# A change to a kernel

A Trainium2 kernel in Tile. Each change is traced through the code before it is run; then its result is given, and at the end why.

## The inputs

From the reference program:

~~~python
kernel_name = 'mk_adj_resnorm_d2_adj_64_15752b'
def setup_inputs(seed: int = 0):
    np.random.seed(seed)
    _w = jnp.asarray
    def _rec_inputs():
        import jax
        import jax.numpy as jnp
        _gk = jax.random.key(seed)
        x = -0.0005207 + 1.001 * jax.random.normal(jax.random.fold_in(_gk, 1), (16, 1024, 64), jnp.float32)
        _w = (1.0 + jnp.arange(1024, dtype=jnp.float32)) ** -0.5
        _w = _w / _w.mean()
        _pij = jnp.clip(0.015625 * _w[:, None] * _w[None, :], 0.0, 1.0)
        _a = jax.random.uniform(jax.random.fold_in(_gk, 2), (1024, 1024)) < _pij
        _a = jnp.logical_or(_a, jnp.swapaxes(_a, -1, -2))
        _a = jnp.logical_or(_a, jnp.eye(1024, dtype=bool))
        _af = _a.astype(jnp.float32)
        _af = _af * jax.random.uniform(jax.random.fold_in(_gk, 3), (1024, 1024), jnp.float32, 0.05, 1)
        adj = _af
        return x, adj
    x, adj = _rec_inputs()
    def _L0_gnn_setup():
        import jax, jax.numpy as jnp
        import numpy as np
        B, N, C_IN, C_OUT = (16, 2048, 64, 64)
        key = jax.random.key(seed)
        ks = jax.random.split(key, 7)
        scale = 1.0 / np.sqrt(C_IN)
        return {'x': jax.random.normal(ks[0], (B, N, C_IN), dtype=jnp.float32), 'adj': jax.random.uniform(ks[1], (N, N), dtype=jnp.float32), 'Wq': jax.random.normal(ks[2], (C_OUT, C_IN), dtype=jnp.float32) * scale, 'bq': jax.random.normal(ks[3], (C_OUT,), dtype=jnp.float32) * scale, 'Wk': jax.random.normal(ks[4], (C_OUT, C_IN), dtype=jnp.float32) * scale, 'bk': jax.random.normal(ks[5], (C_OUT,), dtype=jnp.float32) * scale, 'Wv': jax.random.normal(ks[6], (C_OUT, C_IN), dtype=jnp.float32) * scale}
    _L0_gnn_all = _L0_gnn_setup()
    _L0_gnn_in = {k: v for k, v in _L0_gnn_all.items() if k in ('Wq', 'bq', 'Wk', 'bk', 'Wv', )}
    del _L0_gnn_all
    def _L1_gnn_setup():
        import jax, jax.numpy as jnp
        import numpy as np
        B, N, IN_SIZE, K, OUT = (32, 2048, 64, 2, 64)
        NUM_MATRICES = 2 * K + 1
        key = jax.random.key(seed)
        k1, k2, k3, k4 = jax.random.split(key, 4)
        inputs_and_state = jax.random.normal(k1, (B, N, IN_SIZE), dtype=jnp.float32)
        support0 = jax.random.uniform(k2, (N, N), dtype=jnp.float32) / N
        support1 = jax.random.uniform(k3, (N, N), dtype=jnp.float32) / N
        fan_in, fan_out = (IN_SIZE * NUM_MATRICES, OUT)
        std = 1.414 * np.sqrt(2.0 / (fan_in + fan_out))
        weight = jax.random.normal(k4, (fan_in, fan_out), dtype=jnp.float32) * std
        bias = jnp.zeros((OUT,), dtype=jnp.float32)
        return {'inputs_and_state': inputs_and_state, 'support0': support0, 'support1': support1, 'weight': weight, 'bias': bias}
    _L1_gnn_all = _L1_gnn_setup()
    _L1_gnn_in = {k: v for k, v in _L1_gnn_all.items() if k in ('weight', 'bias', )}
    del _L1_gnn_all
    return {
        "x": x,
        "adj": adj,
        "L0_gnn_Wq": _L0_gnn_in["Wq"],
        "L0_gnn_bq": _L0_gnn_in["bq"],
        "L0_gnn_Wk": _L0_gnn_in["Wk"],
        "L0_gnn_bk": _L0_gnn_in["bk"],
        "L0_gnn_Wv": _L0_gnn_in["Wv"],
        "L1_gnn_weight": _L1_gnn_in["weight"],
        "L1_gnn_bias": _L1_gnn_in["bias"],
    }
~~~

## The kernel

This version passes the check below. Parts that the changes do not touch are left out, as marked.

~~~python
from contextlib import ExitStack
import concourse.bass as bass
import concourse.tile as tile
from concourse import mybir
from concourse.bass import ts
from concourse.masks import make_identity
from concourse._compat import with_exitstack
FP = mybir.dt.float32
AF = mybir.ActivationFunctionType
ALU = mybir.AluOpType
AX = mybir.AxisListType
@with_exitstack
def gnn_kernel(
    ctx: ExitStack,
    tc: tile.TileContext,
    x: bass.AP,
    adjT: bass.AP,
    wqT: bass.AP,
    bq: bass.AP,
    wkT: bass.AP,
    bk: bass.AP,
    wvT: bass.AP,
# ... lines 23 to 25 left out
):
    nc = tc.nc
    N, B, C = out.shape
    P = 128
    K8 = N // P
    NP = B // 2
    HP = NP // 2
    H = 512
    G = 16
    EPS = 1e-5
    WARM = 7
    assert 2 * C == P and N == 2 * H and B * C == 2 * H and 2 * K8 == G and B == G
    const = ctx.enter_context(tc.tile_pool(name="const", bufs=1))
    big = ctx.enter_context(tc.tile_pool(name="big", bufs=1))
    small = ctx.enter_context(tc.tile_pool(name="small", bufs=4))
    att = ctx.enter_context(tc.tile_pool(name="att", bufs=2))
    psum = ExitStack()
    pf, pacc, psc = (
        to.enter_context(tc.tile_pool(name=name, bufs=bufs, space=bass.MemoryType.PSUM))
        for to, name, bufs in ((ctx, "pf", 2), (ctx, "pacc", 1), (psum, "psc", 2))
    )
    dram = ctx.enter_context(tc.tile_pool(name="dram", bufs=2, space=bass.MemoryType.DRAM))
    ctx.enter_context(tc.manual_schedule())
    half = [slice(j * C, (j + 1) * C) for j in range(2)]
    def f_tile(name):
        return pf.tile([P, H], FP, tag="f", name=name)
    def sc_tile(name):
        return psc.tile([P, N], FP, tag="sc", name=name)
    xs = big.tile([P, NP, K8, P], FP, tag="xs", name="xs")
    aT = big.tile([P, K8, N], FP, tag="aT", name="aT")
    g2 = const.tile([P, P], FP, tag="g2", name="g2")
    nc.vector.memset(g2, 0.0)
    early = att.tile([P, N], FP, tag="oT", name="early", bufs=1)
    wqk = early[0:C, 0:128].rearrange("p (s c) -> p s c", s=2)
    w1s = early[:, 256:576].rearrange("p (s c) -> p s c", s=5)
    wv2 = const.tile([P, P], FP, tag="wv2", name="wv2")
    nc.vector.memset(wv2, 0.0)
    bks = const.tile([C, 1], FP, tag="bks", name="bks")
    b1r = const.tile([1, C], FP, tag="b1r", name="b1r")
    a_in = adjT.rearrange("(k p) i -> p k i", p=P)
    x_in = x.rearrange("p q k b c -> p q k (b c)")
    def load_x(pairs, ks):
        nc.sync.dma_start(xs[:, pairs, ks], x_in[:, pairs, ks])
    def load_a(ks, r):
        nc.sync.dma_start(aT[:, ks, ts(r, H)], a_in[:, ks, ts(r, H)])
    first = slice(0, 2)
# ... lines 72 to 91 left out
    for _ in range(WARM):
        nc.tensor.matmul(idle[:, 0:P], g2, g2, start=True, stop=True)
    ident = const.tile([P, P], FP, tag="ident", name="ident")
    make_identity(nc, ident)
    expo = const.tile([P, G], FP, tag="expo", name="expo")
    nc.vector.memset(expo, -0.5)
    ones = const.tile([1, P], FP, tag="ones", name="ones")
    nc.vector.memset(ones, 1.0)
    def centred(w):
        rows, n, _ = w.shape
        s = small.tile([P, n], FP, tag="cs", name="cs")
        nc.vector.tensor_reduce(s[0:rows], w, AX.X, ALU.add)
        nc.vector.scalar_tensor_tensor(
            w, s[0:rows, :, None].to_broadcast([rows, n, C]), -1.0 / C, w, op0=ALU.mult, op1=ALU.add
        )
    w3 = const.tile([P, 3, C], FP, tag="w3", name="w3")
    w24 = const.tile([P, C], FP, tag="w24", name="w24")
    def value_weights():
        for j in range(2):
            centred(wv2[half[j], None, half[j]])
    def mix_weights():
        nc.vector.tensor_add(w24, w1s[:, 2], w1s[:, 4])
        nc.vector.tensor_scalar(w3[:, 0], w24, 2.0, None, op0=ALU.mult)
        nc.vector.tensor_add(w3[:, 1], w1s[:, 1], w1s[:, 3])
        nc.vector.tensor_sub(w3[:, 2], w1s[:, 0], w24)
        for j in range(2):
            nc.vector.tensor_add(w3[half[j], 2], w3[half[j], 2], ident[half[j], half[j]])
        centred(w3)
    UY = big.tile([P, K8, 2 * H], FP, tag="uy", name="UY")
    XB = big.tile([P, K8, 2 * H], FP, tag="xb", name="XB")
    K4 = K8 // 2
    Q = H // 2
    S = big.tile([P, 3, K4, H], FP, tag="s", name="S")
    def a_block(r, c):
        return aT[:, K4 * c : K4 * (c + 1), H * r : H * (r + 1)]
    SIDE = {
        1: a_block(0, 0), 2: a_block(0, 1), 3: S[:, 2], 4: a_block(1, 1),
        5: S[:, 0], 6: S[:, 1], 7: a_block(1, 0),
    }
    def sums_of_adj(*which):
        for n in which:
            out, x, y, op = {
                3: (SIDE[7], SIDE[1], SIDE[7], ALU.subtract),
                2: (SIDE[6], SIDE[4], SIDE[7], ALU.subtract),
                1: (SIDE[5], SIDE[6], SIDE[1], ALU.add),
                4: (SIDE[3], SIDE[2], SIDE[6], ALU.subtract),
            }[n]
            nc.vector.tensor_tensor(out, x, y, op)
    def quarter(big_tile, h, r, c):
        t = big_tile[:, K4 * r : K4 * (r + 1), h * H + c * Q : h * H + (c + 1) * Q]
        return t.rearrange("p k (q f) -> p q k f", q=2)
    def x_quarter(h, r, c):
        q = HP * h + 2 * c
        return xs[:, q : q + 2, K4 * r : K4 * (r + 1)]
    def into(big_tile, h):
        def d(r, c, group):
            i = K4 * r + group[0]
            t = big_tile[:, i : i + len(group), h * H + c * Q : h * H + (c + 1) * Q]
            return t.rearrange("p g (q f) -> p g q f", q=2)
        return d
    def into_x(h):
        def d(r, c, group):
            q, i = HP * h + 2 * c, K4 * r + group[0]
            return xs[:, q : q + 2, i : i + len(group)].rearrange("p q g f -> p g q f")
        return d
    def place(t):
        return t.rearrange("p (k q f) -> p q k f", k=K4, q=2)
    FIRST = {
        1: "u=", 2: "00=", 4: "10=", 6: "10+p u+p", 7: "10+p 11=", 5: "11+p u+p", 3: "01=",
    }
    SECOND = {
        1: "u=", 2: "00=", 6: "u+p", 7: "10= 11=", 4: "10+p", 5: "11+p u+p", 3: "01=",
    }
    THIRD = {
# ... lines 166 to 168 left out
    class Hop:
        def __init__(self, b, d, t, u, todo):
            self.b, self.d, self.u, self.todo = b, d, u, todo
            self.side = {1: b(0, 0), 2: b(1, 0), 3: b(1, 1), 4: t[3], 5: t[0], 6: t[1], 7: t[2]}
        def sums(self, *which):
            b, s = self.b, self.side
            for n in which:
                out, x, y = {
                    1: (s[5], b(0, 1), b(0, 0)), 2: (s[6], b(1, 1), s[5]),
                    3: (s[7], s[6], b(0, 0)), 4: (s[4], b(1, 0), s[6]),
                }[n]
                nc.vector.tensor_tensor(out, x, y, ALU.subtract)
        def unit(self, po, n, i, k, split, start):
            for t in range(2 if split else 1):
                w = C if split else P
                j = i * P + t * w
                nc.tensor.matmul(
                    po[t * w : (t + 1) * w], SIDE[n][:, k, j : j + w], self.side[n][:, :, k, :],
                    start=start, stop=True, skip_group_check=True,
                )
        def product(self, po, n, group, split, first=True):
            for g, i in enumerate(group):
                for k in range(K4):
                    self.unit(po[:, ts(g, Q)], n, i, k, split, first and g % 2 == 0 and k == 0)
        def evict(self, po, n, group, copy=nc.vector.tensor_copy):
            po = po[:, 0 : len(group) * Q].rearrange("p (g q f) -> p g q f", q=2, f=P)
            u = self.u[:, group[0] : group[-1] + 1].rearrange("p g (q f) -> p g q f", q=2)
            for op in self.todo[n].split():
                if op == "u=":
                    copy(u, po)
                elif op == "u+p":
                    nc.vector.tensor_tensor(u, po, u, ALU.add)
                else:
                    d = self.d(int(op[0]), int(op[1]), group)
                    x, y = {"=": (po, u), "+p": (po, d), "+u": (u, d)}[op[2:]]
                    nc.vector.tensor_tensor(d, x, y, ALU.add)
    A4 = P // 32
    XT, GT, ACC, PU, OT, SQ, RSTD, X0T, XM = ({} for _ in range(9))
    def by_block(t):
        return t.rearrange("c (k a n) -> c a k n", k=K8, a=A4)
    def by_place(t):
        return t.rearrange("c (a k n) -> c a k n", k=K8, a=A4)
    def rows(p):
        return xs[:, p].rearrange("p k (b c) -> p (k b) c", b=2)
    def xT(p):
        if p not in XT:
            XT[p] = att.tile([P, N], FP, tag="xT", name="xT")
        return XT[p]
    def first_xT(b):
        pt = f_tile("pt")
        for k in range(4):
            nc.tensor.transpose(pt[:, ts(k, P)], xs[:, 0, 4 * b + k], ident)
        return lambda: nc.scalar.activation(
            by_place(xT(0))[:, :, 4 * b : 4 * b + 4],
            pt.rearrange("c (k a n) -> c a k n", k=4, a=A4), AF.Copy,
        )
    def transposed(p, dst):
        t = att.tile([P, N], FP, tag="t", name="blocks", bufs=1)
        nc.vector.transpose(
            t.rearrange("p (b k n) -> p k b n", b=A4, k=K8),
            xs[:, p].rearrange("p k (b n) -> p k b n", b=A4),
        )
        d = dram.tile([P, N], FP, tag="d", name="d")
        nc.sync.dma_start(d, t)
        for b in range(A4):
            nc.sync.dma_start(
                dst[32 * b : 32 * b + 32].rearrange("c (a w) -> c a w", a=A4),
                d.rearrange("(a c) (b w) -> b c a w", a=A4, b=A4)[b],
            )
    def project(p):
        GT[p] = att.tile([P, N], FP, tag="GT", name="GT")
        pq = [f_tile(f"pq{j}") for j in range(2)]
        for b in range(2):
            for j in range(2):
                nc.tensor.matmul(
                    pq[j][half[b]], g2[half[j], half[j]], xT(p)[half[j], ts(b, H)],
                    start=True, stop=True,
                )
        def evict():
            for j in range(2):
                for b in range(2):
                    g = by_block(GT[p])[half[j], 2 * b : 2 * b + 2]
                    q = pq[j][half[b]].rearrange("c (a k n) -> c a k n", a=2, k=K8)
                    if j == 0:
                        nc.vector.tensor_scalar(g, q, gb[half[b]], None, op0=ALU.add)
                    else:
                        nc.scalar.activation(g, q, AF.Identity, bias=gb[half[b]])
        return evict
    def means(p):
        XM[p] = small.tile([P, G], FP, tag="xm", name="xm", bufs=NP)
        nc.vector.tensor_reduce(XM[p], rows(p), AX.X, ALU.add)
        nc.vector.tensor_scalar(XM[p], XM[p], 1.0 / C, None, op0=ALU.mult)
    def centre(p):
        nc.vector.tensor_tensor(
            rows(p), rows(p), XM[p][:, :, None].to_broadcast([P, G, C]), ALU.subtract
        )
    def scores(p, m):
        sc = [sc_tile(f"sc{j}") for j in range(2)]
        for h in range(2):
            for j in range(2):
                nc.tensor.matmul(
                    sc[j][:, ts(h, H)], GT[p][half[j], ts(m, P)], xT(p)[half[j], ts(h, H)],
                    start=True, stop=True,
                )
        return sc
    def exps(p, m, sc):
        sm = small.tile([P, 2], FP, tag="es", name="es")
        es = []
        for j in range(2):
            nm = small.tile([P, 1], FP, tag="nm", name="nm")
            nc.vector.tensor_reduce(nm, sc[j], AX.X, ALU.max, negate=True)
            e = att.tile([P, N], FP, tag="e", name="e", bufs=4)
            nc.scalar.activation(e, sc[j], AF.Exp, bias=nm, accum_out=sm[:, j : j + 1])
            es.append(e)
        PU[p, m] = (es, sm)
    def scaled(p, m):
        es, sm = PU[p, m]
        ri = small.tile([P, 2], FP, tag="ri", name="ri")
        nc.vector.reciprocal(ri, sm)
        us = small.tile([P, 2, C], FP, tag="us", name="us")
        nc.vector.tensor_tensor(
            us, UY[:, m, ts(p, P)].rearrange("p (j c) -> p j c", j=2),
            ri[:, :, None].to_broadcast([P, 2, C]), ALU.mult,
        )
        PU[p, m] = (es, us)
    def weighted(p, m):
        if m == 0:
            ACC[p] = pacc.tile([P, N], FP, tag="acc", name="acc")
        es, us = PU.pop((p, m))
        for h in range(2):
            for j in range(2):
                nc.tensor.matmul(
                    ACC[p][half[j], ts(h, H)], us[:, j], es[j][:, ts(h, H)],
                    start=(m == 0), stop=(m == K8 - 1),
                )
    def attended(p):
        OT[p] = att.tile([P, N], FP, tag="oT", name="oT", bufs=1)
        nc.scalar.activation(by_block(OT[p]), by_place(ACC.pop(p)), AF.Copy)
    def values(p, po=None):
        po = po or [f_tile(f"po{j}") for j in range(2)]
        for k in range(K8):
            for t in range(2):
                for j in range(2):
                    n = k * P + t * C
                    nc.tensor.matmul(
                        po[j][half[t], ts(k, C)], OT[p][half[j], n : n + C], wv2[half[j], half[j]],
                        start=True, stop=True,
                    )
        def add(j):
            r = xs[:, p, :, half[j]]
            nc.vector.tensor_add(r, po[j].rearrange("p (k c) -> p k c", c=C), r)
        return [lambda j=j: add(j) for j in range(2)]
    def inv_std(sq, n):
        var = small.tile([P, n], FP, tag="var", name="var")
        rows_ = var.rearrange("p (s r) -> p s r", s=sq.shape[1]) if len(sq.shape) == 4 else var
        nc.vector.tensor_reduce(rows_, sq, AX.X, ALU.add)
        nc.vector.tensor_scalar(var, var, EPS, None, op0=ALU.add)
        rstd = small.tile([P, n], FP, tag="rstd", name="rstd", bufs=8)
        nc.gpsimd.tensor_tensor(rstd, var, expo[:, 0:n], ALU.pow)
        return rstd
    def squared(p):
        SQ[p] = att.tile([P, G, C], FP, tag="t", name="sq", bufs=1)
        nc.scalar.activation(SQ[p], rows(p), AF.Square, scale=C**-0.5)
    def spread(p):
        RSTD[p] = inv_std(SQ.pop(p), G)
    def normed(p):
        rstd = RSTD.pop(p)[:, :, None].to_broadcast([P, G, C])
        nc.vector.tensor_tensor(rows(p), rows(p), rstd, ALU.mult)
    def x0T(p):
        X0T[p] = att.tile([P, N], FP, tag="oT", name="x0T", bufs=1)
        transposed(p, X0T[p])
    def x0T_in_order(p):
        t = att.tile([P, N], FP, tag="o", name="x0T_k", bufs=1)
        nc.scalar.activation(by_block(t), by_place(X0T[p]), AF.Copy)
        X0T[p] = t
    def mix(p, kk, pm=None):
        pm = pm or [f_tile(f"pm{j}") for j in range(2)]
        pm = [t.rearrange("p (s k c) -> p s k c", s=4, k=2) for t in pm]
        for k in range(2):
            for j in range(2):
                nc.tensor.matmul(
                    pm[j][:, 0:3, k], X0T[p][half[j], ts(kk + k, P)], w3[half[j]],
                    start=True, stop=True,
                )
        def part(dst, j):
            return dst[:, kk : kk + 2, p * P + j * C : p * P + (j + 1) * C]
        def by_scalar():
            for j in range(2):
                nc.scalar.activation(part(UY, j), pm[j][:, 0], AF.Copy)
                nc.scalar.activation(part(XB, j), pm[j][:, 1], AF.Copy)
        def by_vector():
            for j in range(2):
                nc.vector.tensor_tensor(
                    xs[:, p, kk : kk + 2, half[j]], pm[j][:, 2],
                    bias[:, None, :].to_broadcast([P, 2, C]), ALU.add,
                )
        return by_scalar, by_vector
    u = att.tile([P, K4, Q], FP, tag="u", name="u", bufs=1)
    ONE = [(i,) for i in range(K4)]
    ALL = tuple(range(K4))
    t = [quarter(XB, 0, r, c) for r, c in ((0, 1), (0, 0), (1, 0), (1, 1))]
    hop_0 = Hop(lambda r, c: x_quarter(0, r, c), into(UY, 0), t, u, FIRST)
    t = [quarter(XB, 1, r, c) for r in range(2) for c in range(2)]
    hop_1 = Hop(lambda r, c: x_quarter(1, r, c), into(UY, 1), t, u, SECOND)
    def stream(n, places):
        for k in range(K4):
            for i in range(K4):
                hop_0.unit(places[i], n, i, k, False, k == 0 and i % 2 == 0)
# ... lines 377 to 398 left out
    gb = const.tile([P, 1], FP, tag="gb", name="gb")
    nc.vector.tensor_copy(gb, pg[:, C : C + 1])
    bias = const.tile([P, C], FP, tag="bias", name="bias")
    nc.vector.tensor_copy(bias, pg[:, P : P + C])
    hop_0.evict(pu[1], 2, ALL)
    sums_of_adj(3)
    pv = pacc.tile([P, N], FP, tag="acc", name="pv")
    hop_0.product(pv, 4, (0, 1), False)
    project(0)()
    sums_of_adj(2)
    hop_0.product(pv[:, H:], 4, (2, 3), False)
    hop_0.evict(pv, 4, ALL)
    sc = scores(0, 0)
    exps(0, 0, sc)
    y = [[quarter(UY, 0, r, c) for c in range(2)] for r in range(2)]
    hop_z = Hop(lambda r, c: y[r][c], into(XB, 0), (y[0][1], y[1][1], y[0][0], y[1][0]), u, THIRD)
    runs = []
    for hop, orders in (
        (hop_0, (((6, 7), ONE), ((5, 3), ONE))),
        (hop_1, (((1, 2), ONE), ((6, 7, 4), ONE), ((5, 3), ONE))),
        (hop_z, (((1, 2), ONE), ((5, 3), ONE), ((6, 7, 4), ONE))),
    ):
        runs += [(hop, n, g) for order, groups in orders for g in groups for n in order]
    more = {(0, 1), (0, 3), (HP + 1, 3), (HP + 2, 3), (NP - 1, 2), (NP - 1, 3)}
    ahead, behind_all = {}, {
        (0, 0): [lambda: transposed(1, xT(1))], (0, 3): [value_weights], (0, 4): [mix_weights],
        (1, 0): [lambda: hop_1.sums(1)], (1, 5): [lambda: hop_1.sums(2)],
        (2, 0): [lambda: hop_1.sums(4)],
        (HP + 2, 5): [lambda: hop_z.sums(2)], (HP + 2, 6): [lambda: hop_z.sums(3)],
        (HP + 2, 7): [lambda: hop_z.sums(4)],
    }
    ahead.update({
        (0, 1): [lambda: sums_of_adj(1)], (0, 2): [lambda: sums_of_adj(4)],
        (2, 0): [lambda: hop_1.sums(3)], (HP + 1, 4): [lambda: hop_z.sums(1)],
    })
    def later(step, do, p):
        behind_all.setdefault(step, []).append(lambda: do(p))
    for p in range(NP):
        later((p, 4 if p else 5), means, p)
        later((p, 6) if p != HP + 2 else (p + 1, 0), centre, p)
        if p + 1 < NP:
            later((p + 1, 1), spread, p)
            later((p + 1, 2), normed, p)
            later((p + 1, 3), x0T, p)
        if p + 2 < NP:
            later((p, 7), lambda p: transposed(p, xT(p)), p + 2)
    mix_of = {(p, m): (p - 1, 2 * (m - 5)) for p in range(1, NP) for m in (5, 6, 7)}
    mix_of.update({(p, 1): (p - 2, K8 - 2) for p in range(2, NP)})
    for m in (6, 7):
        del mix_of[NP - 1, m]
    def run():
        hop, n, group = runs.pop(0)
        po = f_tile(f"p{n}")
        hop.product(po, n, group, True)
        return lambda: hop.evict(po, n, group)
    late, late_too = [run() for _ in range(2)], []
    for p in range(NP):
        q = p - 1
        for m in range(K8):
            nxt = (p, m + 1) if m + 1 < K8 else (p + 1, 0)
            if nxt[0] < NP:
                sc = scores(*nxt)
            scaled(p, m)
            for evict in late:
                evict()
            late = []
            for do in ahead.get((p, m), ()):
                do()
            if m == 1 and p:
                squared(q)
            if m == 5 and p:
                x0T_in_order(q)
            behind = late_too + [run()]
            late_too = []
            weighted(p, m)
            if nxt[0] < NP:
                exps(*nxt, sc)
            for evict in behind:
                evict()
            for do in behind_all.get((p, m), ()):
                do()
            if m == K8 - 1:
                attended(p)
            if (p, m) in more:
                (late_too if m == 1 else late).append(run())
            if m == 0 and p:
                late += values(q)
            if m == 2 and p + 1 < NP:
                late.append(project(p + 1))
            if (p, m) in mix_of:
                late += mix(*mix_of[p, m])
    assert not runs
    for evict in late:
        evict()
    STEPS = (1, 2, 7, 5, 6, 4, 3)
    CHAIN = {6: 1, 3: 5, 4: 7}
    TO = {1: ("00",), 2: ("00",), 5: ("11",), 6: ("01", "10", "11"), 7: ("11",), 3: ("01",), 4: ("10",)}
    FRESH = {(1, "00"), (7, "11"), (6, "01"), (6, "10")}
    q = NP - 1
    for_pool, for_vector = [], []
    def behind(pool=2, vector=1):
        for _ in range(min(vector, len(for_vector))):
            for_vector.pop(0)()
        for _ in range(min(pool, len(for_pool))):
            for_pool.pop(0)()
    def product(po, a, b, start):
        for g in range(2):
            for k in range(a.shape[1]):
                nc.tensor.matmul(
                    po[:, ts(g, b.shape[1] * P)], a[:, k, ts(g, P)], b[:, :, k, :],
                    start=start and g == 0 and k == 0, stop=True, skip_group_check=True,
                )
    def step(po, n, a, b, d, fresh=False, to=TO):
        product(po, a, b, n not in CHAIN)
        n_q = b.shape[1]
        src = po[:, 0 : 2 * n_q * P].rearrange("p (g q f) -> p g q f", q=n_q, f=P)
        for to in to[n]:
# ... lines 516 to 522 left out
    hop_z = Hop(lambda r, c: y1[r][c], None, t, None, None)
    d_z = into(XB, 1)
    held = {}
    TO_Z = {**TO, 5: ("11", "01"), 7: ("11", "10")}
    def z_step(n, g, **kw):
        step(
            held[CHAIN.get(n, n), g], n, SIDE[n][:, :, ts(g, 2 * P)], hop_z.side[n],
            lambda r, c: d_z(r, c, (2 * g, 2 * g + 1)), to=TO_Z,
        )
        behind(**kw)
    def z_block(r, c):
        return XB[:, K4 * r : K4 * (r + 1), ts(c, H)]
    T_F = [UY[:, K4 * r : K4 * (r + 1), ts(c, H)] for r in range(2) for c in range(2)]
    B_F = {
# ... lines 537 to 539 left out
    def sum_of_z(n, k):
        x, y = {
            1: (z_block(0, 1), z_block(0, 0)), 2: (z_block(1, 1), T_F[0]),
            3: (T_F[1], z_block(0, 0)), 4: (z_block(1, 0), T_F[1]),
        }[n]
        x, y, o = (t[:, 2 * k : 2 * k + 2] for t in (x, y, T_F[n - 1]))
        nc.vector.tensor_tensor(o, x, y, ALU.subtract)
    def tiles(*tags):
        return [
            att.tile([P, N], FP, tag=tag, name=f"in_{tag}", bufs={"e": 4, "xT": 2, "GT": 2}.get(tag, 1))
            for tag in tags
        ]
    def blocks_of(t, n):
        return [
            t_[:, ts(j, 2 * n)].rearrange("p (k f) -> p k f", k=2)
            for t_ in t for j in range(N // (2 * n))
        ]
    class Inner:
        def __init__(self, n, b, sa, tb):
            a = {(r, c): SIDE[n][:, 2 * c : 2 * c + 2, ts(r, Q)] for r in range(2) for c in range(2)}
            b = {(r, c): b(r, c) for r in range(2) for c in range(2)}
            self.a = {1: a[0, 0], 2: a[0, 1], 3: sa[3], 4: a[1, 1], 5: sa[0], 6: sa[1], 7: sa[2]}
            self.b = {1: b[0, 0], 2: b[1, 0], 3: b[1, 1], 4: tb[3], 5: tb[0], 6: tb[1], 7: tb[2]}
            sub, add = ALU.subtract, ALU.add
            self.of_a = (
                (sa[2], a[0, 0], a[1, 0], sub), (sa[1], a[1, 1], sa[2], sub),
                (sa[0], sa[1], a[0, 0], add), (sa[3], a[0, 1], sa[1], sub),
            )
            self.of_b = (
                (tb[0], b[0, 1], b[0, 0], sub), (tb[1], b[1, 1], tb[0], sub),
                (tb[2], tb[1], b[0, 0], sub), (tb[3], b[1, 0], tb[1], sub),
            )
        @staticmethod
        def sums(which, engine=nc.gpsimd):
            return [lambda x=x: engine.tensor_tensor(*x) for x in which]
        def step(self, n, four_banks, d, fresh=False):
            i = {1: 0, 2: 1, 7: 2, 5: 3}[CHAIN.get(n, n)]
            b = self.b[n].rearrange("p k (q f) -> p q k f", f=P)
            step(four_banks[i], n, self.a[n], b, d, fresh)
    def of_full(n, tags):
        t = tiles(*tags)
        return Inner(
            n, lambda r, c: B_F[n][:, 2 * r : 2 * r + 2, ts(c, Q)],
            blocks_of(t[:2], Q), blocks_of(t[2:], Q),
        )
    def of_z(n, sa, tb):
        return Inner(n, lambda r, c: hop_z.side[n][:, c, 2 * r : 2 * r + 2], sa, tb)
    def in_z(r, c):
        def d(r_, c_):
            k, f = K4 * r + 2 * r_, H + Q * c + P * c_
            return XB[:, k : k + 2, f : f + P].rearrange("p g (q f) -> p g q f", q=1)
        return d
    def own(c):
        t = [att.tile([P, 2, K4, P], FP, tag="e", name=f"own{c}", bufs=4) for c in range(2)]
        return t, lambda r, c: t[c][:, :, 2 * r : 2 * r + 2].rearrange("p q g f -> p g q f")
    def in_x(r, c):
        def d(r_, c_):
            p, k = HP * c + 2 * c_, K4 * r + 2 * r_
            return xs[:, p : p + 2, k : k + 2].rearrange("p q g f -> p g q f")
        return d
    def added(t, r, c):
        def do(j):
            p = HP * c + 2 * j
            nc.gpsimd.dma_start(xs[:, p : p + 2, K4 * r : K4 * (r + 1)], t[j], accum_op=ALU.add)
        return [lambda j=j: do(j) for j in range(2)]
    count = [0]
    class Norm:
        def __init__(self, k, nk, p, n, fast=True):
            self.k, self.nk, self.p, self.n, self.fast = k, nk, p, n, fast
        def square(self):
# ... lines 610 to 617 left out
        def variance(self):
            self.rstd = inv_std(self.sq, self.nk * 2 * self.n)
# ... lines 620 to 637 left out
    W = SIDE[1].rearrange("p k (q f) -> p k q f", f=P)
    def d_w(r, c):
        return W[:, 2 * r : 2 * r + 2, 2 * c : 2 * c + 2]
    def add_w(c, i):
        x_ = xs[:, HP * c : HP * (c + 1), K4 + i : K4 + i + 2]
        w_ = W[:, i : i + 2].rearrange("p k q f -> p q k f")
        nc.vector.tensor_tensor(x_, w_, x_, ALU.add)
    psum.close()
    pw = ctx.enter_context(tc.tile_pool(name="pw", bufs=4, space=bass.MemoryType.PSUM))
    w = [pw.tile([P, H], FP, tag="w", name=f"w{i}") for i in range(4)]
    wide = pacc.tile([P, N], FP, tag="acc", name="wide")
    held.update({
        (1, 0): wide[:, 0:H], (1, 1): wide[:, H:], (2, 0): w[0], (2, 1): w[3],
        (5, 0): w[1], (5, 1): w[0], (7, 0): w[3], (7, 1): w[2],
    })
    X, Y = ("xT", "xT", "GT", "GT"), ("o", "t", "oT", "u")
    one = of_full(1, X)
    (a3, a2, a1, a4), of_b = one.of_a, one.of_b
    for_vector += one.sums((a3, *of_b[:3], a2, a1, of_b[3], a4), nc.vector)
    for evict in mix(q - 1, 2):
        evict()
    z_step(2, 0, vector=2)
    for evict in values(q, w[1:3]):
        evict()
    squared(q)
    z_step(1, 0, vector=2)
    for evict in mix(q - 1, K8 - 4):
        evict()
    spread(q)
    z_step(2, 1, vector=2)
    for evict in mix(q - 1, K8 - 2):
        evict()
    normed(q)
    x0T(q)
    for do in for_vector:
        do()
    for_vector.clear()
    U, d_u = own(0)
    for i, n in enumerate(STEPS):
        one.step(n, w, d_u, True)
        behind()
        if i == 4:
            x0T_in_order(q)
    for kk, banks in (0, None), (2, (w[1], w[0])):
        for evict in mix(q, kk, banks):
            evict()
    hop_z.sums(1)
    V, d_v = own(1)
    t = [v.rearrange("p q k f -> p (q k f)") for v in V]
    z3 = of_z(
        3, blocks_of(t, Q),
        [SIDE[1][:, k, 0:Q].rearrange("p (k f) -> p k f", k=2) for k in range(K4)],
    )
    t = tiles(*X[:3])
    z4 = of_z(4, blocks_of(t[:2], Q), blocks_of(t[2:], P))
    for do in added(U, 0, 0) + z3.sums(z3.of_a) + z4.sums(z4.of_a):
        do()
    z_step(1, 1)
    for evict in mix(q, K8 - 4):
        evict()
    z_step(5, 0)
    for evict in mix(q, K8 - 2):
        evict()
    hop_z.sums(2)
    z_step(5, 1)
    hop_z.sums(3, 4)
    two = of_full(2, Y)
    for do in (
        z3.sums(z3.of_b) + z4.sums(z4.of_b) + two.sums(two.of_a) + two.sums(two.of_b)
    ):
        do()
# ... lines 709 to 711 left out
    turn = [f_tile(f"w{i}") for i in (4, 5)] + [w[i] for i in (1, 0, 3, 2)]
    def next_banks(n):
        b = turn[:n]
        turn[:] = turn[n:] + b
        return b
# ... lines 717 to 760 left out
        po = next_banks(1)[0][:, 0 : cols.stop - cols.start]
# ... lines 762 to 770 left out
    late = [Norm(k, 2, HP, HP, fast) for k, fast in ((4, False), (6, False), (0, True), (2, True))]
# ... lines 772 to 774 left out
    for do in added(U, 1, 0):
# ... lines 776 to 805 left out
_OUTS = [((1024, 16, 64), "float32")]
def kernel(**inputs):
# ... lines 808 to 826 left out
    arrays, args = {}, []
    for name, v in laid.items():
        v = _np.ascontiguousarray(v)
        arrays[f"in_{name}_dram"] = v
        args.append(nc.dram_tensor(f"in_{name}_dram", v.shape, _mybir.dt.from_np(v.dtype), kind="ExternalInput").ap())
    for i, (shape, dtype) in enumerate(_OUTS):
        dt = _mybir.dt.from_np(_np.dtype(dtype))
        args.append(nc.dram_tensor(f"out_{i}_dram", shape, dt, kind="ExternalOutput").ap())
# ... lines 835 to 840 left out
~~~

## The check

Each version is built for the chip and then run in the instruction-level simulator with its race detector on. The run must end, and the outputs must be finite and agree with the reference within bounds. A version can fail by a data race, a semaphore race, a deadlock, NaN or inf, wrong values, a read of memory that it has not written, or a refusal by the build. The simulator fills memory that was never written with NaN and refuses most reads of bytes that still belong to an earlier tile. Tile gives a tile its slot at its first write; tiles of one tag take their slots in the order in which the code first writes them, while other ready work may be reordered; a deadlock over slots is found when the kernel is built.

## Change 1, to the kernel above

~~~diff
--- before.py
+++ after.py
@@ -42,13 +42,17 @@
     psum = ExitStack()
     pf, pacc, psc = (
         to.enter_context(tc.tile_pool(name=name, bufs=bufs, space=bass.MemoryType.PSUM))
-        for to, name, bufs in ((ctx, "pf", 2), (ctx, "pacc", 1), (psum, "psc", 2))
+        for to, name, bufs in ((ctx, "pf", 1), (ctx, "pacc", 1), (psum, "psc", 2))
     )
     dram = ctx.enter_context(tc.tile_pool(name="dram", bufs=2, space=bass.MemoryType.DRAM))
     ctx.enter_context(tc.manual_schedule())
     half = [slice(j * C, (j + 1) * C) for j in range(2)]
-    def f_tile(name):
-        return pf.tile([P, H], FP, tag="f", name=name)
+    f_last = [1]
+    def f_tile(name, other=False):
+        n = 1 - f_last[0]
+        if not other:
+            f_last[0] = n
+        return pf.tile([P, H], FP, tag=f"f{n}", name=name)
     def sc_tile(name):
         return psc.tile([P, N], FP, tag="sc", name=name)
     xs = big.tile([P, NP, K8, P], FP, tag="xs", name="xs")
@@ -186,6 +190,17 @@
                     po[t * w : (t + 1) * w], SIDE[n][:, k, j : j + w], self.side[n][:, :, k, :],
                     start=start, stop=True, skip_group_check=True,
                 )
+        def quadrants(self, po, n, i, t, ks):
+            for k in ks:
+                last = [
+                    nc.tensor.matmul(
+                        po[half[c]], SIDE[n][half[t], k, i * P + c * C : i * P + (c + 1) * C],
+                        self.side[n][half[t], :, k, :],
+                        start=t == 0 and k == 0, stop=True, skip_group_check=True,
+                    )
+                    for c in range(2)
+                ]
+            return last
         def product(self, po, n, group, split, first=True):
             for g, i in enumerate(group):
                 for k in range(K4):
@@ -235,25 +250,27 @@
                 dst[32 * b : 32 * b + 32].rearrange("c (a w) -> c a w", a=A4),
                 d.rearrange("(a c) (b w) -> b c a w", a=A4, b=A4)[b],
             )
-    def project(p):
-        GT[p] = att.tile([P, N], FP, tag="GT", name="GT")
-        pq = [f_tile(f"pq{j}") for j in range(2)]
+    def project(p, j, pq):
+        if j == 0:
+            GT[p] = att.tile([P, N], FP, tag="GT", name="GT")
         for b in range(2):
-            for j in range(2):
-                nc.tensor.matmul(
-                    pq[j][half[b]], g2[half[j], half[j]], xT(p)[half[j], ts(b, H)],
-                    start=True, stop=True,
-                )
-        def evict():
-            for j in range(2):
-                for b in range(2):
-                    g = by_block(GT[p])[half[j], 2 * b : 2 * b + 2]
-                    q = pq[j][half[b]].rearrange("c (a k n) -> c a k n", a=2, k=K8)
-                    if j == 0:
-                        nc.vector.tensor_scalar(g, q, gb[half[b]], None, op0=ALU.add)
-                    else:
-                        nc.scalar.activation(g, q, AF.Identity, bias=gb[half[b]])
-        return evict
+            nc.tensor.matmul(
+                pq[half[b]], g2[half[j], half[j]], xT(p)[half[j], ts(b, H)], start=True, stop=True
+            )
+        def by_scalar():
+            for b in range(2):
+                put(nc.scalar, b)
+        def by_vector():
+            for b in range(2):
+                put(nc.vector, b)
+        def put(engine, b):
+            g = by_block(GT[p])[half[j], 2 * b : 2 * b + 2]
+            q = pq[half[b]].rearrange("c (a k n) -> c a k n", a=2, k=K8)
+            if engine is nc.vector:
+                nc.vector.tensor_scalar(g, q, gb[half[b]], None, op0=ALU.add)
+            else:
+                nc.scalar.activation(g, q, AF.Identity, bias=gb[half[b]])
+        return (None, by_vector) if j == 0 else (by_scalar, None)
     def means(p):
         XM[p] = small.tile([P, G], FP, tag="xm", name="xm", bufs=NP)
         nc.vector.tensor_reduce(XM[p], rows(p), AX.X, ALU.add)
@@ -262,25 +279,23 @@
         nc.vector.tensor_tensor(
             rows(p), rows(p), XM[p][:, :, None].to_broadcast([P, G, C]), ALU.subtract
         )
-    def scores(p, m):
-        sc = [sc_tile(f"sc{j}") for j in range(2)]
-        for h in range(2):
-            for j in range(2):
-                nc.tensor.matmul(
-                    sc[j][:, ts(h, H)], GT[p][half[j], ts(m, P)], xT(p)[half[j], ts(h, H)],
-                    start=True, stop=True,
-                )
-        return sc
-    def exps(p, m, sc):
-        sm = small.tile([P, 2], FP, tag="es", name="es")
-        es = []
-        for j in range(2):
-            nm = small.tile([P, 1], FP, tag="nm", name="nm")
-            nc.vector.tensor_reduce(nm, sc[j], AX.X, ALU.max, negate=True)
-            e = att.tile([P, N], FP, tag="e", name="e", bufs=4)
-            nc.scalar.activation(e, sc[j], AF.Exp, bias=nm, accum_out=sm[:, j : j + 1])
-            es.append(e)
-        PU[p, m] = (es, sm)
+    def scores(sc, p, m, j, h):
+        return [
+            nc.tensor.matmul(
+                sc[half[c], ts(h, H)], GT[p][half[j], m * P + c * C : m * P + (c + 1) * C],
+                xT(p)[half[j], ts(h, H)], start=True, stop=True,
+            )
+            for c in range(2)
+        ]
+    def exps(p, m, j, sc):
+        if j == 0:
+            PU[p, m] = ([], small.tile([P, 2], FP, tag="es", name="es"))
+        es, sm = PU[p, m]
+        nm = small.tile([P, 1], FP, tag="nm", name="nm")
+        nc.vector.tensor_reduce(nm, sc, AX.X, ALU.max, negate=True)
+        e = att.tile([P, N], FP, tag="e", name="e", bufs=4)
+        nc.scalar.activation(e, sc, AF.Exp, bias=nm, accum_out=sm[:, j : j + 1])
+        es.append(e)
     def scaled(p, m):
         es, sm = PU[p, m]
         ri = small.tile([P, 2], FP, tag="ri", name="ri")
@@ -291,33 +306,32 @@
             ri[:, :, None].to_broadcast([P, 2, C]), ALU.mult,
         )
         PU[p, m] = (es, us)
-    def weighted(p, m):
-        if m == 0:
+    def weighted(p, m, t, h):
+        if m == 0 and t == 0 and h == 0:
             ACC[p] = pacc.tile([P, N], FP, tag="acc", name="acc")
-        es, us = PU.pop((p, m))
-        for h in range(2):
-            for j in range(2):
-                nc.tensor.matmul(
-                    ACC[p][half[j], ts(h, H)], us[:, j], es[j][:, ts(h, H)],
-                    start=(m == 0), stop=(m == K8 - 1),
-                )
+        es, us = PU[p, m]
+        return [
+            nc.tensor.matmul(
+                ACC[p][half[j], ts(h, H)], us[half[t], j], es[j][half[t], ts(h, H)],
+                start=m == 0 and t == 0, stop=m == K8 - 1, skip_group_check=True,
+            )
+            for j in range(2)
+        ]
     def attended(p):
         OT[p] = att.tile([P, N], FP, tag="oT", name="oT", bufs=1)
         nc.scalar.activation(by_block(OT[p]), by_place(ACC.pop(p)), AF.Copy)
-    def values(p, po=None):
-        po = po or [f_tile(f"po{j}") for j in range(2)]
+    def values(p, j, po):
         for k in range(K8):
             for t in range(2):
-                for j in range(2):
-                    n = k * P + t * C
-                    nc.tensor.matmul(
-                        po[j][half[t], ts(k, C)], OT[p][half[j], n : n + C], wv2[half[j], half[j]],
-                        start=True, stop=True,
-                    )
-        def add(j):
+                n = k * P + t * C
+                nc.tensor.matmul(
+                    po[half[t], ts(k, C)], OT[p][half[j], n : n + C], wv2[half[j], half[j]],
+                    start=True, stop=True,
+                )
+        def add():
             r = xs[:, p, :, half[j]]
-            nc.vector.tensor_add(r, po[j].rearrange("p (k c) -> p k c", c=C), r)
-        return [lambda j=j: add(j) for j in range(2)]
+            nc.vector.tensor_add(r, po.rearrange("p (k c) -> p k c", c=C), r)
+        return None, add
     def inv_std(sq, n):
         var = small.tile([P, n], FP, tag="var", name="var")
         rows_ = var.rearrange("p (s r) -> p s r", s=sq.shape[1]) if len(sq.shape) == 4 else var
@@ -341,28 +355,30 @@
         t = att.tile([P, N], FP, tag="o", name="x0T_k", bufs=1)
         nc.scalar.activation(by_block(t), by_place(X0T[p]), AF.Copy)
         X0T[p] = t
-    def mix(p, kk, pm=None):
-        pm = pm or [f_tile(f"pm{j}") for j in range(2)]
-        pm = [t.rearrange("p (s k c) -> p s k c", s=4, k=2) for t in pm]
+    def mix(p, kk, j, pm):
+        pm = pm.rearrange("p (s k c) -> p s k c", s=4, k=2)
         for k in range(2):
-            for j in range(2):
+            for c in range(2):
+                n = (kk + k) * P + c * C
                 nc.tensor.matmul(
-                    pm[j][:, 0:3, k], X0T[p][half[j], ts(kk + k, P)], w3[half[j]],
+                    pm[half[c], 0:3, k], X0T[p][half[j], n : n + C], w3[half[j]],
                     start=True, stop=True,
                 )
-        def part(dst, j):
+        def part(dst):
             return dst[:, kk : kk + 2, p * P + j * C : p * P + (j + 1) * C]
         def by_scalar():
-            for j in range(2):
-                nc.scalar.activation(part(UY, j), pm[j][:, 0], AF.Copy)
-                nc.scalar.activation(part(XB, j), pm[j][:, 1], AF.Copy)
+            nc.scalar.activation(part(UY), pm[:, 0], AF.Copy)
+            nc.scalar.activation(part(XB), pm[:, 1], AF.Copy)
         def by_vector():
-            for j in range(2):
-                nc.vector.tensor_tensor(
-                    xs[:, p, kk : kk + 2, half[j]], pm[j][:, 2],
-                    bias[:, None, :].to_broadcast([P, 2, C]), ALU.add,
-                )
+            nc.vector.tensor_tensor(
+                xs[:, p, kk : kk + 2, half[j]], pm[:, 2],
+                bias[:, None, :].to_broadcast([P, 2, C]), ALU.add,
+            )
         return by_scalar, by_vector
+    def both(what, *args, banks=None):
+        banks = banks or [f_tile(f"both{j}") for j in range(2)]
+        evict = [what(*args, j, banks[j]) for j in range(2)]
+        return [do for turn in zip(*evict) for do in turn if do]
     u = att.tile([P, K4, Q], FP, tag="u", name="u", bufs=1)
     ONE = [(i,) for i in range(K4)]
     ALL = tuple(range(K4))
@@ -404,92 +420,171 @@
     sums_of_adj(3)
     pv = pacc.tile([P, N], FP, tag="acc", name="pv")
     hop_0.product(pv, 4, (0, 1), False)
-    project(0)()
+    for do in both(project, 0):
+        do()
     sums_of_adj(2)
     hop_0.product(pv[:, H:], 4, (2, 3), False)
     hop_0.evict(pv, 4, ALL)
-    sc = scores(0, 0)
-    exps(0, 0, sc)
+    sc = [sc_tile(f"sc{j}") for j in range(2)]
+    for h in range(2):
+        for j in range(2):
+            scores(sc[j], 0, 0, j, h)
+    for j in range(2):
+        exps(0, 0, j, sc[j])
     y = [[quarter(UY, 0, r, c) for c in range(2)] for r in range(2)]
     hop_z = Hop(lambda r, c: y[r][c], into(XB, 0), (y[0][1], y[1][1], y[0][0], y[1][0]), u, THIRD)
     runs = []
     for hop, orders in (
         (hop_0, (((6, 7), ONE), ((5, 3), ONE))),
         (hop_1, (((1, 2), ONE), ((6, 7, 4), ONE), ((5, 3), ONE))),
-        (hop_z, (((1, 2), ONE), ((5, 3), ONE), ((6, 7, 4), ONE))),
+        (hop_z, (((1, 2), ONE), ((3,), ONE), ((5,), ONE), ((6, 7, 4), ONE))),
     ):
         runs += [(hop, n, g) for order, groups in orders for g in groups for n in order]
-    more = {(0, 1), (0, 3), (HP + 1, 3), (HP + 2, 3), (NP - 1, 2), (NP - 1, 3)}
-    ahead, behind_all = {}, {
-        (0, 0): [lambda: transposed(1, xT(1))], (0, 3): [value_weights], (0, 4): [mix_weights],
-        (1, 0): [lambda: hop_1.sums(1)], (1, 5): [lambda: hop_1.sums(2)],
-        (2, 0): [lambda: hop_1.sums(4)],
-        (HP + 2, 5): [lambda: hop_z.sums(2)], (HP + 2, 6): [lambda: hop_z.sums(3)],
-        (HP + 2, 7): [lambda: hop_z.sums(4)],
-    }
-    ahead.update({
-        (0, 1): [lambda: sums_of_adj(1)], (0, 2): [lambda: sums_of_adj(4)],
-        (2, 0): [lambda: hop_1.sums(3)], (HP + 1, 4): [lambda: hop_z.sums(1)],
-    })
-    def later(step, do, p):
-        behind_all.setdefault(step, []).append(lambda: do(p))
+    two_runs = {(0, 1), (0, 2), (1, 0), (HP, 5), (HP + 1, 5), (HP + 1, 6)}
+    first_gap, second_gap = {}, {}
+    def at(gap, step, do, *args):
+        gap.setdefault(step, []).append(lambda: do(*args))
+    at(second_gap, (0, 0), lambda: transposed(1, xT(1)))
+    at(first_gap, (0, 1), sums_of_adj, 1)
+    at(first_gap, (0, 2), sums_of_adj, 4)
+    at(second_gap, (0, 3), value_weights)
+    at(second_gap, (0, 5), mix_weights)
+    for step, n in ((1, 0), 1), ((1, 1), 2), ((1, 6), 4), ((2, 1), 3):
+        at(second_gap, step, hop_1.sums, n)
+    for step, n in ((HP + 1, 1), 1), ((HP + 2, 0), 2), ((HP + 2, 1), 3), ((HP + 2, 5), 4):
+        at(second_gap, step, hop_z.sums, n)
     for p in range(NP):
-        later((p, 4 if p else 5), means, p)
-        later((p, 6) if p != HP + 2 else (p + 1, 0), centre, p)
+        at(second_gap, (p, 5 if p != HP + 2 else 6), means, p)
+        if p in (HP + 1, NP - 1):
+            at(second_gap, (p, 6), centre, p)
+        else:
+            at(first_gap, (p + 1, 0), centre, p)
         if p + 1 < NP:
-            later((p + 1, 1), spread, p)
-            later((p + 1, 2), normed, p)
-            later((p + 1, 3), x0T, p)
+            at(second_gap, (p + 1, 2), spread, p)
+            at(second_gap, (p + 1, 3), normed, p)
+            at(first_gap, (p + 1, 4), x0T, p)
         if p + 2 < NP:
-            later((p, 7), lambda p: transposed(p, xT(p)), p + 2)
-    mix_of = {(p, m): (p - 1, 2 * (m - 5)) for p in range(1, NP) for m in (5, 6, 7)}
-    mix_of.update({(p, 1): (p - 2, K8 - 2) for p in range(2, NP)})
-    for m in (6, 7):
-        del mix_of[NP - 1, m]
-    def run():
+            at(second_gap, (p, 7), lambda p: transposed(p, xT(p)), p + 2)
+    small_of = {(p, 1): (values, p - 1) for p in range(1, NP)}
+    small_of.update({(p, 4): (project, p + 1) for p in range(NP - 1)})
+    for p in range(NP - 2):
+        for i, step in enumerate(((p + 1, 7), (p + 2, 0), (p + 2, 2), (p + 2, 3))):
+            small_of[step] = (mix, p, 2 * i)
+    class Mark:
+        def __init__(self, name):
+            self.n = []
+        def put(self, instructions):
+            self.n = list(instructions)
+        def wait(self, n):
+            pass
+    SYNC = mybir.DependencyInfo(mybir.DependencyClass.Sync, mybir.DependencyReason.DATA)
+    def after(instructions, marks):
+        for i, k in zip(instructions, marks):
+            tc.add_manual_dep(i.ins, k.ins.name, SYNC)
+    m_run, m_sum0, m_sum1, m_scores = (Mark(n) for n in ("run", "sum0", "sum1", "scores"))
+    class Run:
+        def __init__(self):
+            self.hop, self.n, self.group = runs.pop(0)
+            self.po = f_tile(f"p{self.n}")[:, 0:Q]
+        def part(self, t, i):
+            last = self.hop.quadrants(self.po, self.n, self.group[0], t, (2 * i, 2 * i + 1))
+            if t == 0 and i == 1:
+                self.mark = last
+            if t == 1 and i == 0:
+                after(last, self.mark)
+        def evict(self):
+            self.hop.evict(self.po, self.n, self.group)
+    def whole_run():
         hop, n, group = runs.pop(0)
         po = f_tile(f"p{n}")
         hop.product(po, n, group, True)
         return lambda: hop.evict(po, n, group)
-    late, late_too = [run() for _ in range(2)], []
+    late = [whole_run() for _ in range(2)]
+    tail, before = None, None
     for p in range(NP):
         q = p - 1
         for m in range(K8):
+            if (p, m) == (NP - 1, K8 - 1):
+                break
             nxt = (p, m + 1) if m + 1 < K8 else (p + 1, 0)
-            if nxt[0] < NP:
-                sc = scores(*nxt)
+            sc = sc_tile("sc0")
+            scores(sc, *nxt, 0, 0)
+            if tail:
+                tail.part(1, 1)
+                tail.evict()
+            scores(sc, *nxt, 0, 1)
+            if before:
+                m_sum0.wait(m_sum0.n)
+                m_sum1.put(weighted(*before, 1, 0))
             scaled(p, m)
             for evict in late:
                 evict()
             late = []
-            for do in ahead.get((p, m), ()):
+            if m == 2 and p:
+                squared(q)
+            if m == 6 and p:
+                x0T_in_order(q)
+            todo = [Run() for _ in range(2 if (p, m) in two_runs else 1)]
+            todo[0].part(0, 0)
+            if before:
+                weighted(*before, 1, 1)
+                if m == 0:
+                    attended(q)
+                PU.pop(before)
+            what = small_of.get((p, m))
+            evict = (None, None)
+            if what:
+                evict = what[0](*what[1:], 0, f_tile("small0", True))
+            sc1 = sc_tile("sc1")
+            m_scores.put(scores(sc1, *nxt, 1, 0))
+            if evict[0]:
+                evict[0]()
+            exps(*nxt, 0, sc)
+            if evict[1]:
+                evict[1]()
+            for do in first_gap.get((p, m), ()):
                 do()
-            if m == 1 and p:
-                squared(q)
-            if m == 5 and p:
-                x0T_in_order(q)
-            behind = late_too + [run()]
-            late_too = []
-            weighted(p, m)
-            if nxt[0] < NP:
-                exps(*nxt, sc)
-            for evict in behind:
-                evict()
-            for do in behind_all.get((p, m), ()):
+            todo[0].part(0, 1)
+            scores(sc1, *nxt, 1, 1)
+            exps(*nxt, 1, sc1)
+            for i in range(2):
+                if len(todo) > 1:
+                    todo[1].part(0, i)
+                    if i:
+                        todo[0].part(1, 0)
+            if what:
+                evict = what[0](*what[1:], 1, f_tile("small1", True))
+                for do in evict:
+                    if do:
+                        do()
+            m_sum1.wait(m_sum1.n)
+            weighted(p, m, 0, 0)
+            if len(todo) > 1:
+                todo[0].part(1, 1)
+                todo[0].evict()
+            m_scores.wait(m_scores.n)
+            m_sum0.put(weighted(p, m, 0, 1))
+            todo[-1].part(1, 0)
+            for do in second_gap.get((p, m), ()):
                 do()
-            if m == K8 - 1:
-                attended(p)
-            if (p, m) in more:
-                (late_too if m == 1 else late).append(run())
-            if m == 0 and p:
-                late += values(q)
-            if m == 2 and p + 1 < NP:
-                late.append(project(p + 1))
-            if (p, m) in mix_of:
-                late += mix(*mix_of[p, m])
+            tail, before = todo[-1], (p, m)
+    tail.part(1, 1)
+    tail.evict()
+    scaled(NP - 1, K8 - 1)
+    m_sum0.wait(m_sum0.n)
+    for h in range(2):
+        weighted(*before, 1, h)
+    evict = whole_run()
+    es, us = PU.pop((NP - 1, K8 - 1))
+    for h in range(2):
+        for j in range(2):
+            nc.tensor.matmul(
+                ACC[NP - 1][half[j], ts(h, H)], us[:, j], es[j][:, ts(h, H)],
+                start=False, stop=True, skip_group_check=True,
+            )
+    attended(NP - 1)
+    evict()
     assert not runs
-    for evict in late:
-        evict()
     STEPS = (1, 2, 7, 5, 6, 4, 3)
     CHAIN = {6: 1, 3: 5, 4: 7}
     TO = {1: ("00",), 2: ("00",), 5: ("11",), 6: ("01", "10", "11"), 7: ("11",), 3: ("01",), 4: ("10",)}
@@ -654,18 +749,18 @@
     one = of_full(1, X)
     (a3, a2, a1, a4), of_b = one.of_a, one.of_b
     for_vector += one.sums((a3, *of_b[:3], a2, a1, of_b[3], a4), nc.vector)
-    for evict in mix(q - 1, 2):
+    for evict in both(mix, q - 1, 0) + both(mix, q - 1, 2, banks=w[1:3]):
         evict()
     z_step(2, 0, vector=2)
-    for evict in values(q, w[1:3]):
+    for evict in both(values, q, banks=w[1:3]):
         evict()
     squared(q)
     z_step(1, 0, vector=2)
-    for evict in mix(q - 1, K8 - 4):
+    for evict in both(mix, q - 1, K8 - 4):
         evict()
     spread(q)
     z_step(2, 1, vector=2)
-    for evict in mix(q - 1, K8 - 2):
+    for evict in both(mix, q - 1, K8 - 2):
         evict()
     normed(q)
     x0T(q)
@@ -679,7 +774,7 @@
         if i == 4:
             x0T_in_order(q)
     for kk, banks in (0, None), (2, (w[1], w[0])):
-        for evict in mix(q, kk, banks):
+        for evict in both(mix, q, kk, banks=banks):
             evict()
     hop_z.sums(1)
     V, d_v = own(1)
@@ -693,10 +788,10 @@
     for do in added(U, 0, 0) + z3.sums(z3.of_a) + z4.sums(z4.of_a):
         do()
     z_step(1, 1)
-    for evict in mix(q, K8 - 4):
+    for evict in both(mix, q, K8 - 4):
         evict()
     z_step(5, 0)
-    for evict in mix(q, K8 - 2):
+    for evict in both(mix, q, K8 - 2):
         evict()
     hop_z.sums(2)
     z_step(5, 1)
~~~

### Trace

**1. The hunks, in order.**
- `pf` goes to `bufs=1`; `f_tile` alternates tags `f0`/`f1`; `other=True` takes the other tag without toggling.
- `Hop.quadrants`: 64-row by 64-column matmuls, row half `t`, into one bank.
- `project`, `values`, `mix` work per `j` on a bank passed in; `both` calls them twice.
- `scores` is split per `(j, h)` and column half; `exps` per `j`.
- `weighted` is split by row half `t` and bank `h` of `ACC`.
- `runs` order for `hop_z` changes; new gap tables; `Mark` (its `wait` is `pass`), `after`, `Run`.
- The main loop is rewritten, stops at (7,7), and gets a hand-written ending.
- The tail calls go through `both`.

Constants: NP=8, HP=4, K8=8, K4=4, Q=256, C=64. Lines 72-91, 166-168 and 377-398 are left out and are not guessed at.

**2. Run count.** 16+28+28 = 72 runs. Consumed: 2 before the loop, 63 steps, 6 from `two_runs`, 1 `whole_run` at the end: 72. `assert not runs` holds.

**3. PSUM space and slots.** `f0`+`f1` take 2 banks, `acc` 2, `sc` 2×2: 8, as before.
- Single-run step with `small_of`: `Run()` takes A. `small0` takes B and is evicted in the step. `small1` takes B again and is evicted at once. The next step evicts the tail A, and its `Run()` takes B.
- Two-run step: `todo[0]`=A, `todo[1]`=B; `todo[0]` is evicted in the step and the tail is B.
- Can a two-run step meet a small tile? `small_of` holds (p,1) for p≥1, (p,4) for p≤6, (p+1,7), (p+2,0), (p+2,2), (p+2,3). `two_runs` is (0,1),(0,2),(1,0),(4,5),(5,5),(5,6). No overlap.
- At (0,0) both `late` tiles are evicted before `Run()` writes.
- `sc0` of step m+1 reuses the slot read by `exps(*nxt, 0, sc)`, written earlier in the code.

No slot cycle appears.

**4. Row tiles in `Run.part`.** The Trainium skill, PSUM page, states that different row tiles may not access one bank at once and that software must synchronise them. Two TensorE instructions get queue order only, so this case needs a wait or an explicit drain. `part(0,1)` stores `self.mark = last`. `part(1,0)` issues k=0 (two matmuls) and k=1 (two matmuls), but `quadrants` returns only the last k, so `after(last, self.mark)` puts the Sync edge on the k=1 pair. The k=0 pair of row tile 64 carries no edge to row tile 0's writes in that bank.

What lies between them? In a single-run step such as (0,0): `todo[0].part(0, 1)`, `scores(sc1, *nxt, 1, 1)`, `weighted(p, m, 0, 0)`, `weighted(p, m, 0, 1)`, then `part(1, 0)`. `weighted(p,m,0,0)` waits on `us` from `scaled(p, m)`, which was issued earlier and does not depend on `part(0,1)`. Six matmuls of distance, no wait on the marked pair.

In (0,1): `todo[0].part(0,1)`, scores, `todo[1].part(0,0)`, `todo[1].part(0,1)`, `todo[0].part(1,0)`: again distance only.

**5. Row tiles in `weighted`.** `ACC[p]` bank h is written by t=0 (partitions 0-63 of `us` and `es`) and t=1 (partitions 64-127), same output partitions `half[j]`, same columns. The apparent guards are `m_sum0.wait`, `m_sum1.wait` and `m_scores.wait`; the body is `pass`, so none emits anything.

TensorE order from step (0,0) into (0,1):
- `weighted(0,0,0,0)` bank 0, rows 0-63; `weighted(0,0,0,1)` bank 1, rows 0-63.
- `part(1,0)`, whose k=1 pair carries an edge to `part(0,1)`, issued before the `weighted` calls, so it does not cover them.
- `scores(sc,0,2,0,0)`, `tail.part(1,1)`, `scores(sc,0,2,0,1)`.
- `weighted(0,0,1,0)` bank 0, rows 64-127.

Does an indirect wait order it? `scores` waits for the `sc` slot, freed by `exps(*nxt,0,sc)`, which depends on scores issued before `weighted(0,0,0,0)`. `us` and `es` were ready earlier. No semaphore tied to the completion of `weighted(0,0,0,0)` or a later matmul is waited on by TensorE: `tail.evict()` is waited on only at the next use of that slot. The Trainium skill, TensorE page, states that matmuls start and end in program order and that different row groups run concurrently; that order does not lift the bank rule of step 4. The two accumulating writes into bank 0 are unordered in the required sense.

The ending is tighter: `weighted(*before, 1, h)` for h=0,1 after `weighted(7,6,0,1)`, with only `part(1,·)` between.

**6. Accumulation bits.** `start=t == 0 and k == 0` clears each column half's quadrants once per run; `po` holds one group per bank. In `weighted`, `start=m == 0 and t == 0` comes once per bank and `j`. t=1 of m=7 is issued in step (p+1,0) before `attended(q)`, and the next `ACC` is first written after it. `stop` changes no bits. Sums are complete.

**7. Data order.** Run index per step: (0,0)→2, (0,1)→3,4, (0,2)→5,6, (0,3)→7, (0,4)→8, (0,7)→11, (1,0)→12,13, (1,3)→16.
- `SIDE[5]` (`sums_of_adj` 1 at (0,1)) is first read by run 8; `SIDE[3]` (at (0,2)) by run 9. Both are written in time.
- `hop_1.sums(1)` at (1,0) writes XB half 1, unused by `hop_0`. `sums(2)` at (1,1) serves n=6 at run 24, step (2,3). `sums(3)` at (2,1) serves run 25; `sums(4)` at (1,6) serves run 26.
- `centre(0)` at (1,0) alters `xs[:,0]`, which is `b(·,0)` for `hop_0`. n=3 reads `b(1,1)`, pairs 2-3, until (1,2); `values(2)` comes at (3,1). `values(0)` at (1,1) follows the centring.
- `hop_1` runs 16-43: (4,0)→37, (4,5)→42,43. UY half 1 is complete early in (4,6)? `scaled(4,0)` reads `UY[:, 0, ts(4, P)]`, quarter (0,0) of half 1, written by n=2 (runs ≤23). Recount: (1,3)=16, (2,0)=21, (3,0)=29, (4,0)=37, (4,5)=42,43. `scaled(4,m)` for m≥4 reads quarter (1,0), finished by n=7 and 4 at run 35. Pairs 6-7 need quarters (·,1), finished by run 43. Closed.
- `hop_z` starts at run 44, step (4,6), reading `y[0][0]` (pairs 0-1); `mix(1,·)` ends at (3,3). n=3 begins at run 52: (4,7)=45, (5,0)=46, (5,5)=51,52, reading pairs 2-3, k 4-7; `mix(3,·)` ends at (5,3). `sums(1)` at (5,1) needs pair 3, k 0-3, mixed at (4,7) and (5,0). n=5 starts at run 56, step (6,0). `sums(2)` at (6,0), `sums(3)` at (6,1), after n=1,3 readers; n=6 at run 60, step (6,4); n=7 (6,5); `sums(4)` at (6,5) before n=4 at (6,6). Closed.
- `project(p+1)` at (p,4) precedes scores at (p,7). The tail adds `mix(q-1, 0)`, covering all four of pair 6.
- The `oT` chain (attended, values at m=1, `x0T` at m=4, copy at m=6) frees in order; tag `e` with 4 slots is read by `weighted(*before,1,1)` before both `exps`.

**8. Weighing.** Counts, slots, bits and data order close. The remaining fault is the pair of row tiles writing one PSUM bank: the `Run` edge misses the k=0 pair, and the `Mark` waits are empty. It is present from step (0,0). The forecast is a PSUM bank conflict reported as a data race; a pass would need program order at that distance to count as sufficient.

Verdict before the run: it fails with a data race (chance of passing: 36 in 100).

### Result

The version failed with a data race.

~~~text
PsumBankConflict: PSUM bank conflict (core 0): PE WRITE(p6_292) and the earlier PE WRITE(p6_292) both use PSUM bank 1, partitions 0-31, and nothing orders them: the earlier instruction is PE instruction #109 and engine PE is only synchronized with PE instructions through #88. PSUM collision: two Tensor Engine matmuls from different row tiles (stationary operands at SBUF partitions 0 and 64, tiling mode 64x64) write the same PSUM bank quadrant (partitions 0-63 and 0-63) without ordering. The PE array runs different row tiles of one tiling mode concurrently; on trn2 this is NRT error 1004 (PSUM_COLLISION) at 4 or more fp32 columns per matmul and silently wrong sums at 1-2 columns.
Prior Instruction I-307 :  PE Matmult out=[dt.float32@p6_292_set:[[512, 64], [1, 256]]] in=[dt.float32@XB_136_set+3072:[[8192, 64], [1, 256]], dt.float32@S_137_set+3712:[[6144, 64], [1, 64]]] start_tensor_calc=False stop_tensor_calc=True tile_size=(64, 64) tile_position=(0, 0) 
Current Instruction I-320 :  PE Matmult out=[dt.float32@p6_292_set:[[512, 64], [1, 256]]] in=[dt.float32@XB_136_set+524288:[[8192, 64], [1, 256]], dt.float32@S_137_set+395392:[[6144, 64], [1, 64]]] start_tensor_calc=False stop_tensor_calc=True tile_size=(64, 64) tile_position=(64, 0) 
~~~

## Why change 1 failed

Another version passed the same check. Against the failing version (the hunks that bear on the fault; 6 others are left out):

~~~diff
--- before.py
+++ after.py
@@ -191,8 +193,9 @@
                     start=start, stop=True, skip_group_check=True,
                 )
         def quadrants(self, po, n, i, t, ks):
+            made = []
             for k in ks:
-                last = [
+                made += [
                     nc.tensor.matmul(
                         po[half[c]], SIDE[n][half[t], k, i * P + c * C : i * P + (c + 1) * C],
                         self.side[n][half[t], :, k, :],
@@ -200,7 +203,7 @@
                     )
                     for c in range(2)
                 ]
-            return last
+            return made
         def product(self, po, n, group, split, first=True):
             for g, i in enumerate(group):
                 for k in range(K4):
@@ -307,16 +308,20 @@
         )
         PU[p, m] = (es, us)
     def weighted(p, m, t, h):
-        if m == 0 and t == 0 and h == 0:
+        if (m, t, h) == (0, 0, 0):
             ACC[p] = pacc.tile([P, N], FP, tag="acc", name="acc")
         es, us = PU[p, m]
-        return [
+        made = [
             nc.tensor.matmul(
                 ACC[p][half[j], ts(h, H)], us[half[t], j], es[j][half[t], ts(h, H)],
                 start=m == 0 and t == 0, stop=m == K8 - 1, skip_group_check=True,
             )
             for j in range(2)
         ]
+        if h == 0 and (t or m):
+            behind_mark(made, sum_mark.pop())
+        if h == 1 and not (t and m == K8 - 1):
+            sum_mark.append(passed(made))
     def attended(p):
         OT[p] = att.tile([P, N], FP, tag="oT", name="oT", bufs=1)
         nc.scalar.activation(by_block(OT[p]), by_place(ACC.pop(p)), AF.Copy)
@@ -470,30 +475,28 @@
     for p in range(NP - 2):
         for i, step in enumerate(((p + 1, 7), (p + 2, 0), (p + 2, 2), (p + 2, 3))):
             small_of[step] = (mix, p, 2 * i)
-    class Mark:
-        def __init__(self, name):
-            self.n = []
-        def put(self, instructions):
-            self.n = list(instructions)
-        def wait(self, n):
-            pass
     SYNC = mybir.DependencyInfo(mybir.DependencyClass.Sync, mybir.DependencyReason.DATA)
-    def after(instructions, marks):
-        for i, k in zip(instructions, marks):
-            tc.add_manual_dep(i.ins, k.ins.name, SYNC)
-    m_run, m_sum0, m_sum1, m_scores = (Mark(n) for n in ("run", "sum0", "sum1", "scores"))
+    sum_mark = []
+    def passed(made):
+        mark = nc.sync.nop(nofuse=True)
+        for i in made:
+            tc.add_manual_dep(mark.ins, i.ins.name, SYNC)
+        return mark
+    def behind_mark(made, mark):
+        for i in made:
+            tc.add_manual_dep(i.ins, mark.ins.name, SYNC)
     class Run:
         def __init__(self):
             self.hop, self.n, self.group = runs.pop(0)
-            self.po = f_tile(f"p{self.n}")[:, 0:Q]
+            self.po = f_tile(f"p{self.n}")
         def part(self, t, i):
-            last = self.hop.quadrants(self.po, self.n, self.group[0], t, (2 * i, 2 * i + 1))
+            made = self.hop.quadrants(self.po[:, 0:Q], self.n, self.group[0], t, (2 * i, 2 * i + 1))
             if t == 0 and i == 1:
-                self.mark = last
+                self.mark = passed(made[-2:])
             if t == 1 and i == 0:
-                after(last, self.mark)
+                behind_mark(made[:2], self.mark)
         def evict(self):
-            self.hop.evict(self.po, self.n, self.group)
+            self.hop.evict(self.po[:, 0:Q], self.n, self.group)
     def whole_run():
         hop, n, group = runs.pop(0)
         po = f_tile(f"p{n}")
~~~

The pair is run 2, `n=6`, group `(1,)`, in step (0,0). I-307 reads `S` at 3712 = 2048 + 3·512 + 128: `t=0`, `k=3`, from `part(0, 1)`. I-320 reads 395392 = 64·6144 + 2048 + 128: `t=1`, `k=0`, from `part(1, 0)`. Both write `po[half[0]]`, partitions 0-63 of one bank, from row tiles 0 and 64.

The deciding rule, from the Trainium skill's PSUM page and repeated by the message: different row tiles must not access one bank at once, and software must order them. `quadrants` rebinds `last` for each `k`, so `after(last, self.mark)` puts its edge only on the `k=1` pair; the `k=0` pair issues first, with no wait for the writes of `part(0, 1)`. The original kernel split these products by columns over all 128 rows, so one row tile wrote the bank.

The repair returns every matmul in `made`, makes `nc.sync.nop` wait on `made[-2:]`, and makes `made[:2]` wait on that mark. This is a real completion wait, a cure; later pairs follow in program order. The repair changes both the pair that carries the edge and its route through another engine; whether a direct edge between two matmuls would give a wait is not run. The second fault, in `weighted`, is absent from the passing version, which orders it through `sum_mark`.

On a chip an overlap at 256 columns raises error 1004, by the same page; whether these two overlap with seven matmuls between them is not run.

The trace in hindsight. Step 4 decided it: it saw that `quadrants` returns only the last `k`, leaving the `k=0` pair of `part(1, 0)` unguarded in step (0,0), exactly the reported pair. A false detail, in step 7: "until (1,2)"; run 15 starts in (1,2), but its `tail.part(1, 1)` is issued in (1,3), still before `values(2)` at (3,1). The result settles step 8's doubt for the check: program order at that distance is not accepted. Step 5's conflict in `ACC` comes later and is not run. No step rested on left-out lines.

To carry over. When a change splits a contraction into row tiles that accumulate into one PSUM bank, check that the first matmul issued from the new row tile waits for completion of the last from the old one. Follow what the helper actually returns to the manual edge, and read the body of anything named like a wait.
